# A change to a kernel

A Trainium2 kernel in Tile for eight cores. Each change is traced through the code before it is run; then its result is given, and at the end why.

## The inputs

From the reference program:

~~~python
kernel_name = 'mk_adj_preln_d2_adj_r2_1636cf'
~~~

The reference program's inputs, by name, type and shape, before any split over the cores:

~~~text
x: bfloat16 [4096, 128]
adj: bfloat16 [4096, 4096]
L0_gnn_embed: bfloat16 [128, 128]
L0_gnn_layer: bfloat16 [256, 128]
L0_gnn_embed_bias: bfloat16 [128]
L0_gnn_layer_bias: bfloat16 [128]
L1_gnn_weight: bfloat16 [128, 128]
L1_gnn_bias: bfloat16 [128]
~~~

## The kernel

This version passes the check below.

~~~python
import contextlib
import ml_dtypes
import numpy as np
import concourse.bass as bass
from concourse import mybir
F32 = mybir.dt.float32
BF16 = mybir.dt.bfloat16
U16 = mybir.dt.uint16
I32 = mybir.dt.int32
U32 = mybir.dt.uint32
AF = mybir.ActivationFunctionType
OP = mybir.AluOpType
AX = mybir.AxisListType
GROUPS = [list(range(8))]
LN_EPS = 1e-5
EPS = 1e-7
MAX_TANH = float(np.float32(1.0 - 1e-6))
MAX_TANH2 = float(np.float32(np.float64(np.float32(1.0 - 1e-6)) ** 2))
STEP = 640.0
BIG = 262144.0
SIGN = 32768.0
TINY = 1e-30
NEG_MIN = float(np.finfo(np.float32).min)
def input_shard_spec():
    c8 = ("core_a", "core_b", "hbm")
    return {"x": (c8, None), "adj": (c8, None)}
def bq(ap, n=128):
    return ap.unsqueeze(2).to_broadcast([128, 4, n])
def bf2(ap):
    return ap.unsqueeze(1).to_broadcast([128, 2, 4])
def bf(ap):
    return ap.unsqueeze(1).to_broadcast([128, 4, ap.shape[-1]])
def kernel(tc, ins, outs):
    nc = tc.nc
    V, S, G, T = nc.vector, nc.scalar, nc.gpsimd, nc.tensor
    x, adj = ins["x"], ins["adj"]
    out = outs[0]
    bf16 = ml_dtypes.bfloat16
    ident_np = np.eye(128, dtype=np.float32)
    tri_np = np.triu(np.full((128, 128), STEP, np.float32), 1) + BIG * ident_np
    const_d = nc.inline_tensor(np.concatenate([ident_np, tri_np], axis=1).astype(bf16), name="const_mats")
    p = np.arange(128)
    digit_np = np.where(p[:, None] // 16 == np.arange(8)[None, :], (p % 16 + 1)[:, None], 0)
    before_np = (p[:, None] < p[None, :]).astype(np.float32)
    limit_np = np.tile(np.repeat([32, 64, 96, 224, 384], 4), (128, 1))
    packed = np.stack([np.where(p < 96, 1, 3), np.where(p < 96, 2, 3), 4 + p // 32], axis=1)
    slot_np = (packed[:, :, None] == np.arange(8)).astype(np.float32).reshape(128, 24)
    const2_np = np.concatenate([digit_np, before_np, np.ones((128, 128)), limit_np, slot_np], axis=1)
    rows = [np.arange(1, 385), np.arange(129, 225), np.arange(1, 33), np.arange(1, 97), np.arange(33, 65)] + [np.arange(1, 33)] * 4
    count_np = np.concatenate(rows)
    count_d = nc.inline_tensor(np.tile(count_np, (128, 1)).astype(np.uint16), name="const_count")
    const2_d = nc.inline_tensor(const2_np.astype(np.float32).astype(bf16), name="const_rank")
    tab = nc.dram_tensor("pool_table", [4097, 128], BF16)
    with contextlib.ExitStack() as st:
        pool = st.enter_context(tc.sbuf_pool(name="sb", bufs=1))
        rot = st.enter_context(tc.sbuf_pool(name="rot", bufs=6))
        mkp = st.enter_context(tc.sbuf_pool(name="mkp", bufs=8))
        ps = st.enter_context(tc.psum_pool(name="ps", bufs=1))
        def sb(name, shape, dt=F32):
            return pool.tile(shape, dt, name=name)
        xs = sb("xs", [128, 4, 128], BF16)
        nc.sync.dma_start(out=xs[:], in_=x[:, :].rearrange("(p q) f -> p q f", q=4))
        cm = sb("cm", [128, 256], BF16)
        nc.scalar.dma_start(out=cm[:], in_=const_d[:, :])
        ident, tri = cm[:, 0:128], cm[:, 128:256]
        we = sb("we", [128, 128], BF16)
        nc.scalar.dma_start(out=we[:], in_=ins["L0_gnn_embed"][:, :])
        b1 = sb("b1", [128, 128], BF16)
        G.dma_start(out=b1[:], in_=ins["L0_gnn_embed_bias"][:].partition_broadcast(128))
        an = [pool.tile([128, 4, 512], BF16, tag=f"an{c}", name=f"an{c}") for c in range(8)]
        adjr = adj[:, :].rearrange("(p q) j -> p q j", q=4)
        for c in range(8):
            nc.sync.dma_start(out=an[c][:], in_=adjr[:, :, c * 512 : (c + 1) * 512])
        wl = sb("wl", [128, 2, 128], BF16)
        b2 = sb("b2", [128, 128], BF16)
        b3 = sb("b3", [128, 1], BF16)
        wg = sb("wg", [128, 128], BF16)
        cm2 = sb("cm2", [128, 308], BF16)
        digit, before, ones2 = cm2[:, 0:8], cm2[:, 8:136], cm2[:, 136:264]
        limit, slot = cm2[:, 264:284], cm2[:, 284:308]
        count = sb("count", [128, 768], U16)
        ones16 = sb("ones16", [128, 16], BF16)
        V.memset(ones16[:], 1.0)
        ones = ones16[:, 0:1]
        ex = sb("ex", [128, 4])
        V.memset(ex[:], -0.5)
        nbig = sb("nbig", [128, 1])
        V.memset(nbig[:], -(BIG - SIGN))
        nsign = sb("nsign", [128, 1])
        V.memset(nsign[:], -SIGN)
        epsc = sb("epsc", [128, 1])
        V.memset(epsc[:], LN_EPS)
        zrow = sb("zrow", [1, 128], BF16)
        V.memset(zrow[:], 0.0)
        accd = sb("accd", [128, 512], BF16)
        at = sb("at", [128, 32, 512], BF16)
        w16 = sb("w16", [128, 32, 512], U16)
        uid = [0]
        def sc(shape=(128, 4)):
            uid[0] += 1
            return pool.tile(list(shape), F32, name=f"sc{uid[0]}")
        def tt(in0, in1, op, shape=(128, 4)):
            o = sc(shape)
            V.tensor_tensor(out=o[:], in0=in0, in1=in1, op=op)
            return o
        def ts(in0, s1, op0, s2=None, op1=None):
            o = sc()
            if op1 is None:
                V.tensor_scalar(out=o[:], in0=in0, scalar1=s1, scalar2=None, op0=op0)
            else:
                V.tensor_scalar(out=o[:], in0=in0, scalar1=s1, scalar2=s2, op0=op0, op1=op1)
            return o
        def stt(in0, s, in1, op0, op1):
            o = sc()
            V.scalar_tensor_tensor(out=o[:], in0=in0, scalar=s, in1=in1, op0=op0, op1=op1)
            return o
        def rowstats(src, mv, q):
            st6 = sc((128, 6))
            V.bn_stats(out=st6[:], in_=src)
            V.bn_aggr(out=mv[:, q], in_=st6[:])
        def rowstats4(srcs, mv):
            st6 = sc((128, 4, 6))
            for q in range(4):
                V.bn_stats(out=st6[:, q], in_=srcs[q])
            for q in range(4):
                V.bn_aggr(out=mv[:, q], in_=st6[:, q])
        def gather(tags, name, srcs):
            dsts = [pool.tile([128, 8, 256], BF16, tag=tags[k], name=f"{name}_{k}") for k in range(2)]
            with tc.collective(replica_groups=GROUPS, shared_outs=[d[:] for d in dsts], sems=2) as cc:
                incs = [
                    cc.remote_dma_broadcast_einops(dsts[k][:], srcs[k][:].rearrange("p q f -> p (q f)"), remote_sem=cc.sems[k], repeat="R p f -> S p R f")
                    for k in range(2)
                ]
                for k in range(2):
                    cc.wait_inc(cc.sems[k], incs[k], acquire=[dsts[k][:]])
            return dsts
        half_tiles = [4 * r + q for half in range(2) for r in range(8) for q in (2 * half, 2 * half + 1)]
        def block(gs, t):
            r, q = divmod(t, 4)
            return gs[q // 2][:, r, (q % 2) * 128 : (q % 2 + 1) * 128]
        def bias_col(w, b, name):
            junk = pool.tile([128, 128], F32, tag="jk", name=name + "_j")
            col = sb(name + "_c", [128, 1])
            V.scalar_tensor_tensor(out=junk[:], in0=w, scalar=1.0, in1=b[:], op0=OP.mult, op1=OP.mult, accum_out=col[:])
            colb = sb(name + "_cb", [128, 1], BF16)
            V.tensor_copy(out=colb[:], in_=col[:])
            return colb
        def sumsq(b, name):
            junk = pool.tile([128, 128], F32, tag="jk", name=name + "_j")
            col = sb(name, [128, 1])
            V.scalar_tensor_tensor(out=junk[:], in0=b[:], scalar=1.0, in1=b[:], op0=OP.mult, op1=OP.mult, accum_out=col[:])
            colp = sb(name + "p", [128, 1])
            V.tensor_scalar(out=colp[:], in0=col[:], scalar1=1.0, scalar2=None, op0=OP.add)
            return col, colp
        def root(src, power):
            lg = sc()
            S.activation(lg[:], src, AF.Ln)
            res = []
            for pw in power:
                o = sc()
                S.activation(o[:], lg[:], AF.Exp, scale=pw)
                res.append(o)
            return res
        def decay(v):
            e = sc()
            S.activation(e[:], v, AF.Exp, scale=-2.0)
            return e
        def bias_cols(y2, y2p, name):
            a1 = sb(name, [128, 1])
            V.tensor_scalar(out=a1[:], in0=y2[:], scalar1=-2.0, scalar2=2.0, op0=OP.mult, op1=OP.add)
            return y2, y2p, a1
        def mob_pre(rgg, gb, cols):
            rg2 = stt(gb, 2.0, rgg[:], OP.mult, OP.mult)
            a0 = ts(rg2[:], cols[1][:], OP.add)
            a2 = ts(rg2[:], -1.0, OP.mult, cols[1][:], OP.add)
            return rg2, a0, a2
        def mob(E, rgg, pre, cols, norm=False):
            rg2, a0, a2 = pre
            y2, y2p, a1 = cols
            t = tt(a2[:], E[:], OP.mult)
            u = ts(E[:], -1.0, OP.mult, 1.0, OP.add)
            e1 = ts(E[:], 1.0, OP.add)
            dp = stt(t[:], a1[:], E[:], OP.add, OP.mult)
            ug2 = tt(u[:], rg2[:], OP.mult)
            ec = stt(e1[:], EPS, e1[:], OP.mult, OP.mult)
            D = tt(dp[:], a0[:], OP.add)
            if norm:
                z = stt(e1[:], y2[:], ug2[:], OP.mult, OP.add)
                uu = tt(u[:], u[:], OP.mult)
            else:
                zz = stt(e1[:], y2p[:], ug2[:], OP.mult, OP.add)
                ur = tt(u[:], rgg[:], OP.mult)
            dc = tt(D[:], ec[:], OP.max)
            if norm:
                qe = tt(z[:], e1[:], OP.mult)
            else:
                urz = tt(ur[:], zz[:], OP.mult)
            rd = sc()
            V.reciprocal(rd[:], dc[:])
            w2 = None
            if norm:
                qq = tt(qe[:], uu[:], OP.add)
                be = stt(E[:], 4.0, rd[:], OP.mult, OP.mult)
                r2 = tt(rd[:], rd[:], OP.mult)
                qd = tt(qq[:], D[:], OP.mult)
                zz = stt(e1[:], y2p[:], ug2[:], OP.mult, OP.add)
                w2 = tt(qd[:], r2[:], OP.mult)
                ur = tt(u[:], rgg[:], OP.mult)
                low = ts(w2[:], EPS * EPS, OP.max)
                clw = ts(w2[:], EPS * EPS, OP.max, MAX_TANH2, OP.min)
                urz = tt(ur[:], zz[:], OP.mult)
                w2 = (low, clw)
            else:
                be = stt(E[:], 4.0, rd[:], OP.mult, OP.mult)
            al = tt(urz[:], rd[:], OP.mult)
            return al, be, w2
        tr_count = [0]
        def at_tr(n, _=None):
            r, u = divmod(n, 2)
            tag = "tp" if tr_count[0] % 5 in (0, 3) else "xr"
            tr_count[0] += 1
            tpa = ps.tile([128, 1024], BF16, tag=tag, bufs=2 if tag == "tp" else 3, name="tpa")
            for v in range(2):
                for q in range(4):
                    src = an[r][:, q].rearrange("p (k s) -> p s k", s=4)[:, 2 * u + v]
                    T.transpose(tpa[:, v * 512 + q * 128 : v * 512 + (q + 1) * 128], src, ident)
            return tpa
        def at_ev(n, tpa, eng):
            dst = at[:, 2 * n : 2 * n + 2].rearrange("p t i -> p (t i)")
            if eng == "a":
                S.copy(dst, tpa[:])
            else:
                V.tensor_copy(out=dst, in_=tpa[:])
        smc = ps.tile([128, 256], F32, tag="sm", bufs=1, name="smc")
        cnt = smc[:, 16:144].rearrange("p (q t) -> p q t", q=4)
        mks = {}
        def mask(r):
            mk = mkp.tile([128, 4, 512], BF16, name="mk")
            V.tensor_scalar(
                out=mk[:].rearrange("p t i -> p (t i)"),
                in0=at[:, 4 * r : 4 * r + 4].rearrange("p t i -> p (t i)"),
                scalar1=0.0, scalar2=None, op0=OP.not_equal,
            )
            mks[r] = mk
        xrs = {}
        def rank_mm(t, tag="xr"):
            mk = mks[t // 4]
            xr = ps.tile([128, 512], F32, tag=tag, bufs=3 if tag == "xr" else 1, name="xr")
            T.matmul(xr[:], lhsT=tri, rhs=mk[:, t % 4], start=True, stop=True)
            for q in range(4):
                n = min(16, 32 - t)
                T.matmul(cnt[:, q, t : t + n], lhsT=mk[:, t % 4, q * 128 : (q + 1) * 128], rhs=ones16[:, 0:n], start=True, stop=True)
            xrs[t] = xr
        def rank_ev(t, eng):
            xr = xrs.pop(t)
            if eng == "a":
                S.activation(w16[:, t], xr[:], AF.Relu, bias=nbig[:])
            else:
                V.tensor_scalar(out=w16[:, t], in0=xr[:], scalar1=BIG - SIGN, scalar2=0.0, op0=OP.subtract, op1=OP.max)
        m1 = {}
        def first_mask(r, eng=None, lo=0, hi=4):
            if r not in m1:
                m1[r] = pool.tile([128, 4, 512], BF16, tag=f"an{r}", name=f"m1_{r}")
            src, dst = w16[:, 4 * r : 4 * r + 4], m1[r][:]
            if eng is S:
                for v in range(lo, hi, 2):
                    sq = pool.tile([128, 1024], BF16, tag="t1", name="sq")
                    S.activation(sq[:].rearrange("p (t i) -> p t i", t=2), src[:, v : v + 2], AF.Square, bias=nsign[:])
                    S.activation(dst[:, v : v + 2], sq[:].rearrange("p (t i) -> p t i", t=2), AF.Relu, bias=1.0, scale=-1.0)
            elif eng is None:
                V.tensor_scalar(
                    out=dst[:, lo:hi].rearrange("p t i -> p (t i)"), in0=src[:, lo:hi].rearrange("p t i -> p (t i)"),
                    scalar1=SIGN, scalar2=None, op0=OP.is_equal,
                )
            else:
                for v in range(lo, hi):
                    eng.tensor_scalar(out=dst[:, v], in0=src[:, v], scalar1=SIGN, scalar2=None, op0=OP.is_equal)
        cds_ps = []
        def codes(t):
            if not cds_ps:
                for k in range(2):
                    cds_ps.append(ps.tile([128, 2, 256], F32, tag="tp", bufs=2, name=f"cd{k}"))
            r, qj = divmod(t, 4)
            for q in range(4):
                n = min(32, 8 * (8 - r))
                dst = cds_ps[q // 2][:, q % 2].rearrange("p (o s) -> p o s", s=4)[:, 8 * r : 8 * r + n, qj]
                T.matmul(dst, lhsT=w16[:, t, q * 128 : (q + 1) * 128].bitcast(BF16), rhs=cm2[:, 0:n], start=True, stop=True)
        queue = list(range(32))
        order = []
        def fill_mm(k=1, tag="xr"):
            for _ in range(k):
                if queue:
                    t = queue.pop(0)
                    rank_mm(t, tag)
                    order.append(t)
        pending_codes = []
        def fill_ev(eng):
            if order:
                t = order.pop(0)
                rank_ev(t, eng)
                pending_codes.append(t)
        def fill_codes(keep=2):
            while len(pending_codes) > keep:
                codes(pending_codes.pop(0))
        PE, ACT, DVE = mybir.EngineType.PE, mybir.EngineType.Activation, mybir.EngineType.DVE
        with tc.manual_schedule(engines={PE, ACT, DVE, mybir.EngineType.Pool}):
            S.preload_act_table_set("natural_log_exp_and_others")
            h = sb("h", [128, 4, 128], BF16)
            sqj = sb("sqj", [128, 4, 128])
            mv, s2u, gg, rs, rs2 = sc((128, 4, 2)), sc(), sc(), sc(), sc()
            rowstats4([xs[:, q] for q in range(4)], mv)
            for q in range(4):
                V.tensor_scalar(out=h[:, q], in0=xs[:, q], scalar1=mv[:, q, 0:1], scalar2=0.0, op0=OP.subtract, op1=OP.max)
                S.activation(sqj[:, q], h[:, q], AF.Square, accum_out=s2u[:, q : q + 1])
            vpe = ts(mv[:, :, 1], LN_EPS, OP.add)
            G.tensor_tensor(out=rs[:], in0=vpe[:], in1=ex[:], op=OP.pow)
            tp = ps.tile([128, 512], BF16, tag="acc", bufs=1, name="tp")
            for q in range(4):
                T.transpose(tp[:, q * 128 : (q + 1) * 128], h[:, q], ident)
            hT = pool.tile([128, 512], BF16, tag="hT", name="hT")
            V.tensor_copy(out=hT[:], in_=tp[:])
            V.reciprocal(rs2[:], vpe[:])
            junk = ps.tile([128, 512], F32, tag="acc", bufs=1, name="junk")
            def keep_warm(k):
                for _ in range(k):
                    T.matmul(junk[:, 0:256], lhsT=ident, rhs=cm[:, 0:256], start=True, stop=True)
            g = ps.tile([128, 4, 128], F32, tag="w", bufs=1, name="g")
            for q in range(4):
                T.matmul(g[:, q], lhsT=hT[:, q * 128 : (q + 1) * 128], rhs=we[:], start=True, stop=True)
            ta0 = at_tr(0)
            ta1 = at_tr(1)
            s2h = tt(s2u[:], rs2[:], OP.mult)
            lo = ts(s2h[:], EPS * EPS, OP.max)
            cl = ts(s2h[:], EPS * EPS, OP.max, MAX_TANH2, OP.min)
            l1, l2 = sc(), sc()
            (rn,) = root(lo[:], (-0.5,))
            S.activation(l2[:], cl[:], AF.Ln, bias=1.0, scale=-1.0)
            n = stt(rn[:], 1.0 / MAX_TANH, cl[:], OP.max, OP.mult)
            for q in range(4):
                S.activation(sqj[:, q], g[:, q], AF.Square, accum_out=gg[:, q : q + 1])
                if q == 1:
                    S.activation(l1[:], n[:], AF.Ln, bias=1.0)
            eb = bias_col(we[:], b1, "eb")
            ycols = bias_cols(*sumsq(b1, "y1"), "y1a")
            for q in range(4):
                T.matmul(smc[:, q : q + 1], lhsT=hT[:, q * 128 : (q + 1) * 128], rhs=eb[:], start=True, stop=True)
            ta2 = at_tr(2)
            keep_warm(3)
            ggc = ts(gg[:], TINY, OP.max)
            rtg, rgg = root(ggc[:], (0.5, -0.5))
            kr = tt(rn[:], rs[:], OP.mult)
            ta = stt(l2[:], -0.5, l1[:], OP.mult, OP.add)
            tk = tt(ta[:], kr[:], OP.mult)
            ta3 = at_tr(3)
            keep_warm(3)
            nv = tt(tk[:], rtg[:], OP.mult)
            eg = decay(nv[:])
            at_ev(0, ta0, "a")
            at_ev(1, ta1, "a")
            pre = mob_pre(rgg, smc[:, 0:4], ycols)
            ta4 = at_tr(4)
            keep_warm(8)
            ta5 = at_tr(5)
            keep_warm(8)
            ta6 = at_tr(6)
            keep_warm(8)
            al, be, (low, clw) = mob(eg, rgg, pre, ycols, norm=True)
            l1w, l2w = sc(), sc()
            t1 = pool.tile([128, 4, 128], F32, tag="t1", name="t1")
            t2 = pool.tile([128, 4, 128], F32, tag="t2", name="t2")
            lgw, rnw = sc(), sc()
            for q in (0, 1):
                S.activation(t2[:, q], b1[:], AF.Copy, scale=be[:, q : q + 1])
            S.activation(lgw[:], low[:], AF.Ln)
            S.activation(l2w[:], clw[:], AF.Ln, bias=1.0, scale=-1.0)
            S.activation(rnw[:], lgw[:], AF.Exp, scale=-0.5)
            for q in (2, 3):
                S.activation(t2[:, q], b1[:], AF.Copy, scale=be[:, q : q + 1])
            for q in range(4):
                V.scalar_tensor_tensor(out=t1[:, q], in0=g[:, q], scalar=al[:, q : q + 1], in1=t2[:, q], op0=OP.mult, op1=OP.add)
                if q == 1:
                    nw = stt(rnw[:], 1.0 / MAX_TANH, clw[:], OP.max, OP.mult)
            S.activation(l1w[:], nw[:], AF.Ln, bias=1.0)
            tw = stt(l2w[:], -0.5, l1w[:], OP.mult, OP.add)
            rl = tt(rnw[:], tw[:], OP.mult)
            v0 = [pool.tile([128, 2, 128], BF16, tag=f"v0_{k}", name=f"v0_{k}") for k in range(2)]
            for q in range(4):
                if q % 2:
                    S.activation(v0[q // 2][:, q % 2], t1[:, q], AF.Copy, scale=rl[:, q : q + 1])
                else:
                    V.tensor_scalar(out=v0[q // 2][:, q % 2], in0=t1[:, q], scalar1=rl[:, q : q + 1], scalar2=None, op0=OP.mult)
            g0 = gather(("ga0", "ga1"), "g0", v0)
            G.dma_start(out=wl[:], in_=ins["L0_gnn_layer"][:, :].rearrange("(c k) f -> k c f", c=2))
            G.dma_start(out=b2[:], in_=ins["L0_gnn_layer_bias"][:].partition_broadcast(128))
            G.dma_start(out=b3[:], in_=ins["L1_gnn_bias"][:].unsqueeze(1))
            G.dma_start(out=cm2[:], in_=const2_d[:, :])
            G.dma_start(out=wg[:], in_=ins["L1_gnn_weight"][:, :])
            G.dma_start(out=count[:], in_=count_d[:, :])
            G.dma_start(out=tab[0:1, :], in_=zrow[:])
            mt = ps.tile([128, 512], F32, tag="acc", bufs=1, name="mt")
            ahead = [2, 3, 4, 5, 6]
            tas = dict(zip(ahead, (ta2, ta3, ta4, ta5, ta6)))
            waiting = [8, 10, 7, 12, 9, 14, 11, 13, 15]
            steps = ahead + waiting
            for k, n in enumerate(steps[:10]):
                at_ev(n, tas.pop(n), "a" if k % 5 in (1, 3) else "v")
                if waiting:
                    m = waiting.pop(0)
                    tas[m] = at_tr(m)
            hq1 = sb("hq1", [128, 4, 128])
            ss1 = sc()
            rest = steps[10:]
            for k, t in enumerate(half_tiles):
                T.matmul(mt[:], lhsT=block(g0, t), rhs=at[:, t], start=(k == 0), stop=(k == 31))
                if k in (1, 4, 7, 10) and rest:
                    n = rest.pop(0)
                    at_ev(n, tas.pop(n), "a" if len(rest) % 2 else "v")
                if k == 12:
                    l1b = bias_col(wl[:, 0], b2, "l1b")
                    l2b = bias_col(wl[:, 1], b2, "l2b")
                    zcols = bias_cols(*sumsq(b2, "y2"), "y2a")
                    for r in range(8):
                        mask(r)
                if k == 14:
                    for q in range(4):
                        T.matmul(smc[:, 4 + q : 5 + q], lhsT=hT[:, q * 128 : (q + 1) * 128], rhs=l1b[:], start=True, stop=True)
                    hq1p = ps.tile([128, 4, 128], F32, tag="w", bufs=1, name="hq1p")
                    for q in range(4):
                        T.matmul(hq1p[:, q], lhsT=hT[:, q * 128 : (q + 1) * 128], rhs=wl[:, 0], start=True, stop=True)
                    for q in range(4):
                        S.activation(hq1[:, q], hq1p[:, q], AF.Copy, scale=rs[:, q : q + 1])
                if k in (16, 18, 20, 22, 24, 26):
                    fill_mm()
                    fill_ev("a")
            fill_mm(2)
            gl1 = tt(smc[:, 4:8], rs[:], OP.mult)
            mT = pool.tile([128, 512], BF16, tag="mT", name="mT")
            msq = pool.tile([128, 512], BF16, tag="msq", name="msq")
            S.activation(msq[:], mt[:], AF.Square)
            S.copy(mT[:], mt[:])
            junk = ps.tile([128, 512], F32, tag="acc", bufs=1, name="junk2")
            fill_ev("a")
            for q in range(4):
                T.matmul(smc[:, 8 + q : 9 + q], lhsT=msq[:, q * 128 : (q + 1) * 128], rhs=ones, start=True, stop=True)
            mc = ts(smc[:, 8:12], TINY, OP.max)
            fill_ev("v")
            rootm, rm = root(mc[:], (0.5, -0.5))
            mq = ps.tile([128, 4, 128], F32, tag="w", bufs=1, name="mq")
            for q in range(4):
                T.matmul(mq[:, q], lhsT=mT[:, q * 128 : (q + 1) * 128], rhs=wl[:, 1], start=True, stop=True)
            for q in range(4):
                T.matmul(smc[:, 12 + q : 13 + q], lhsT=mT[:, q * 128 : (q + 1) * 128], rhs=l2b[:], start=True, stop=True)
            gbm = sc()
            V.tensor_copy(out=gbm[:], in_=smc[:, 12:16])
            fill_mm(3)
            keep_warm(4)
            em = decay(rootm[:])
            fill_ev("a")
            fill_mm(1)
            keep_warm(4)
            fill_ev("a")
            fill_mm(1)
            keep_warm(9)
            t1 = pool.tile([128, 4, 128], F32, tag="t1", name="t1b")
            t2 = pool.tile([128, 4, 128], F32, tag="t2", name="t2b")
            qv = sb("qv", [128, 4, 128])
            gg2 = sc()
            def qvec(q):
                V.scalar_tensor_tensor(out=qv[:, q], in0=mq[:, q], scalar=ram[:, q : q + 1], in1=hq1[:, q], op0=OP.mult, op1=OP.add)
            e1m = ts(em[:], 1.0, OP.add)
            um = ts(em[:], -1.0, OP.mult, 1.0, OP.add)
            rem = sc()
            V.reciprocal(rem[:], e1m[:])
            urm = tt(um[:], rm[:], OP.mult)
            thm = tt(um[:], rem[:], OP.mult)
            ram = tt(urm[:], rem[:], OP.mult)
            th2 = tt(thm[:], thm[:], OP.mult)
            qvec(0)
            nc2 = tt(th2[:], s2h[:], OP.add)
            gb2 = tt(gbm[:], ram[:], OP.mult)
            loc = ts(nc2[:], EPS * EPS, OP.max)
            clc = ts(nc2[:], EPS * EPS, OP.max, MAX_TANH2, OP.min)
            l1c, l2c, lgc, rnc = sc(), sc(), sc(), sc()
            S.activation(lgc[:], loc[:], AF.Ln)
            S.activation(l2c[:], clc[:], AF.Ln, bias=1.0, scale=-1.0)
            S.activation(rnc[:], lgc[:], AF.Exp, scale=-0.5)
            qvec(1)
            qvec(2)
            for q in (0, 1):
                S.activation(t2[:, q], qv[:, q], AF.Square, accum_out=gg2[:, q : q + 1])
            ncl = stt(rnc[:], 1.0 / MAX_TANH, clc[:], OP.max, OP.mult)
            S.activation(l1c[:], ncl[:], AF.Ln, bias=1.0)
            fill_ev("a")
            qvec(3)
            for q in (2, 3):
                V.scalar_tensor_tensor(out=t1[:, q], in0=qv[:, q], scalar=1.0, in1=qv[:, q], op0=OP.mult, op1=OP.mult, accum_out=gg2[:, q : q + 1])
            tcn = stt(l2c[:], -0.5, l1c[:], OP.mult, OP.add)
            ggq = ts(gg2[:], TINY, OP.max)
            rtq, rgq = root(ggq[:], (0.5, -0.5))
            tkc = tt(tcn[:], rnc[:], OP.mult)
            gb2 = tt(gb2[:], gl1[:], OP.add)
            nv2 = tt(tkc[:], rtq[:], OP.mult)
            eq = decay(nv2[:])
            pre2 = mob_pre(rgq, gb2[:], zcols)
            alz, bez, _ = mob(eq, rgq, pre2, zcols)
            for k in range(10):
                fill_mm()
                fill_ev("a")
                if k >= 2:
                    fill_codes(len(pending_codes) - 2)
            x1 = sb("x1", [128, 4, 128])
            h1 = [pool.tile([128, 2, 128], BF16, tag=f"v0_{k}", name=f"h1_{k}") for k in range(2)]
            mv1 = sc((128, 4, 2))
            G.tensor_scalar(out=t1[:, 3], in0=b2[:], scalar1=bez[:, 3:4], scalar2=None, op0=OP.mult)
            G.tensor_tensor(out=t1[:, 3], in0=t1[:, 3], in1=xs[:, 3], op=OP.add)
            for q in range(3):
                V.scalar_tensor_tensor(out=t1[:, q], in0=b2[:], scalar=bez[:, q : q + 1], in1=xs[:, q], op0=OP.mult, op1=OP.add)
            for q in range(4):
                V.scalar_tensor_tensor(out=x1[:, q], in0=qv[:, q], scalar=alz[:, q : q + 1], in1=t1[:, q], op0=OP.mult, op1=OP.add)
            rowstats4([x1[:, q] for q in range(4)], mv1)
            lg1, rs1 = sc(), sc()
            S.activation(lg1[:], mv1[:, :, 1], AF.Ln, bias=epsc[:])
            S.activation(rs1[:], lg1[:], AF.Exp, scale=-0.5)
            for q in (0, 2):
                V.tensor_scalar(out=t1[:, q], in0=x1[:, q], scalar1=mv1[:, q, 0:1], scalar2=0.0, op0=OP.subtract, op1=OP.max)
            nmr = stt(mv1[:, :, 0], -1.0, rs1[:], OP.mult, OP.mult)
            for q in (0, 2):
                V.tensor_scalar(out=h1[q // 2][:, q % 2], in0=t1[:, q], scalar1=rs1[:, q : q + 1], scalar2=None, op0=OP.mult)
                S.activation(h1[q // 2][:, q % 2 + 1], x1[:, q + 1], AF.Relu, bias=nmr[:, q + 1 : q + 2], scale=rs1[:, q + 1 : q + 2])
            g1 = gather(("gb0", "gb1"), "g1", h1)
            k = 0
            while queue or order:
                fill_mm()
                fill_ev("v" if k % 2 else "a")
                k += 1
                if queue:
                    fill_codes()
            ut = ps.tile([128, 512], F32, tag="acc", bufs=1, name="ut")
            for k, t in enumerate(half_tiles):
                T.matmul(ut[:], lhsT=block(g1, t), rhs=at[:, t], start=(k == 0), stop=(k == 31))
                if k in (3, 5, 7):
                    fill_codes((7 - k) // 2)
            cds = pool.tile([128, 4, 256], F32, tag="cds", name="cds")
            S.activation(cds[:, 0:2], cds_ps[0][:], AF.Copy, scale=-(2.0**122))
            S.activation(cds[:, 2:4], cds_ps[1][:], AF.Copy, scale=-(2.0**122))
            cmx = sb("cmx", [128, 4, 32])
            V.tensor_copy(out=cmx[:], in_=cnt)
            some = sb("some", [128, 4, 32])
            for r in (4, 5):
                first_mask(r, G)
            deg, nonempty = sc(), sc()
            mx1 = sc((128, 1))
            V.tensor_scalar(out=some[:], in0=cmx[:], scalar1=1.0, scalar2=None, op0=OP.min)
            V.tensor_reduce(out=deg[:], in_=cmx[:], axis=AX.X, op=OP.add)
            V.tensor_reduce(out=nonempty[:], in_=some[:], axis=AX.X, op=OP.add)
            V.tensor_reduce(out=mx1[:], in_=cmx[:], axis=AX.XY, op=OP.max)
            b3f = sb("b3f", [128, 1])
            V.tensor_copy(out=b3f[:], in_=b3[:])
            degb = ts(deg[:], 0.0, OP.is_equal, NEG_MIN, OP.mult)
            for r in range(4):
                first_mask(r)
            x1d = sb("x1d", [128, 4, 128])
            G.tensor_tensor(out=x1d[:], in0=x1[:], in1=bq(degb[:]), op=OP.add)
            mx8 = sb("mx8", [128, 32])
            ix8 = sb("ix8", [128, 32], U32)
            for q in range(4):
                V.max(out=mx8[:, q * 8 : q * 8 + 8], in_=cds[:, q])
            for q in range(4):
                V.max_index(out=ix8[:, q * 8 : q * 8 + 8], in_max=mx8[:, q * 8 : q * 8 + 8], in_values=cds[:, q])
            mi = sb("mi", [128, 32], I32)
            V.tensor_copy(out=mi[:], in_=mx8[:])
            ix3 = sb("ix3", [128, 32], U32)
            V.tensor_scalar(out=ix3[:], in0=ix8[:], scalar1=3, scalar2=None, op0=OP.bitwise_and)
            base = sb("base", [128, 32])
            V.tensor_scalar(out=base[:], in0=ix8[:], scalar1=16.0, scalar2=-3.0, op0=OP.mult, op1=OP.add)
            dg = sb("dg", [128, 5, 32], I32)
            for k in range(5):
                V.tensor_scalar(out=dg[:, k], in0=mi[:], scalar1=5 * k, scalar2=31, op0=OP.logical_shift_right, op1=OP.bitwise_and)
            V.scalar_tensor_tensor(out=base[:], in0=ix3[:], scalar=-15.0, in1=base[:], op0=OP.mult, op1=OP.add)
            cand = sb("cand", [128, 5, 32])
            V.scalar_tensor_tensor(out=cand[:], in0=dg[:], scalar=4.0, in1=base[:].unsqueeze(1).to_broadcast([128, 5, 32]), op0=OP.mult, op1=OP.add)
            V.scalar_tensor_tensor(out=cand[:], in0=dg[:], scalar=0.0, in1=cand[:], op0=OP.is_gt, op1=OP.mult)
            J = sb("J", [128, 4, 8])
            for q in range(4):
                V.max(out=J[:, q], in_=cand[:, :, q * 8 : q * 8 + 8])
            has = sb("has", [128, 4, 8])
            V.tensor_scalar(out=has[:], in0=J[:], scalar1=0.0, scalar2=None, op0=OP.is_gt)
            ind = sb("ind", [128, 5, 4], BF16)
            V.tensor_copy(out=ind[:, 0], in_=has[:, :, 4])
            for k in range(4):
                V.tensor_tensor(out=ind[:, k + 1], in0=has[:, :, 3 - k], in1=has[:, :, 4 - k], op=OP.subtract)
            jh = sb("jh", [128, 4, 2, 8], BF16)
            V.tensor_copy(out=jh[:, :, 0], in_=J[:])
            V.tensor_tensor(out=jh[:, :, 1], in0=J[:], in1=jh[:, :, 0], op=OP.subtract)
            pos = smc[:, 144:164]
            indf = ind[:].rearrange("p c q -> p (c q)")
            T.matmul(pos, lhsT=before, rhs=indf, start=True, stop=False)
            for k in range(19):
                T.matmul(smc[:, 145 + k : 164], lhsT=ones2, rhs=indf[:, k : k + 1].to_broadcast([128, 19 - k]), start=False, stop=(k == 18))
            later = tt(deg[:], nonempty[:], OP.subtract)
            found = sc()
            V.tensor_reduce(out=found[:], in_=has[:], axis=AX.X, op=OP.add)
            pp = sc((128, 20))
            V.scalar_tensor_tensor(out=pp[:], in0=pos, scalar=1.0, in1=indf, op0=OP.add, op1=OP.mult)
            pe = sc()
            V.tensor_reduce(out=pe[:], in_=pp[:].rearrange("p (c q) -> p q c", c=5), axis=AX.X, op=OP.add)
            X = sb("X", [128, 4, 768], BF16)
            for q in range(4):
                V.tensor_scalar(out=X[:, q], in0=count[:], scalar1=pe[:, q : q + 1], scalar2=None, op0=OP.is_equal)
            fl = sb("fl", [128, 29])
            V.tensor_tensor(out=fl[:, 9:29], in0=pp[:], in1=limit, op=OP.is_gt)
            V.tensor_tensor(out=fl[:, 0:4], in0=found[:], in1=later[:], op=OP.not_equal)
            V.tensor_scalar(out=fl[:, 4:8], in0=mx8[:].rearrange("p (q k) -> p q k", q=4)[:, :, 0], scalar1=float(2**24), scalar2=None, op0=OP.is_ge)
            V.tensor_scalar(out=fl[:, 8:9], in0=mx1[:], scalar1=6.0, scalar2=None, op0=OP.is_gt)
            f1b = sb("f1b", [128, 1], BF16)
            V.tensor_reduce(out=f1b[:], in_=fl[:], axis=AX.X, op=OP.max)
            first_mask(6)
            uT = pool.tile([128, 512], BF16, tag="mT", name="uT")
            pT = pool.tile([128, 512], BF16, tag="msq", name="pT")
            pr = [sb(f"pr{k}", [128, 256], BF16) for k in range(2)]
            prw = pool.tile([128, 512], BF16, tag="hT", name="prw")
            zps, pts = [], []
            for hf in range(2):
                hs = slice(hf * 256, (hf + 1) * 256)
                S.copy(uT[:, hs], ut[:, hs])
                zp = ps.tile([128, 256], F32, tag="w" if hf == 0 else "xr", bufs=1 if hf == 0 else 3, name="zp")
                T.matmul(zp[:], lhsT=wg[:], rhs=uT[:, hs], start=True, stop=True)
                zps.append(zp)
            for hf in range(2):
                hs = slice(hf * 256, (hf + 1) * 256)
                S.activation(pT[:, hs], zps[hf][:], AF.Relu, bias=b3f[:])
                pt = ps.tile([128, 256], BF16, tag="xr", bufs=3, name="pt")
                for q in range(2):
                    T.transpose(pt[:, q * 128 : (q + 1) * 128], pT[:, hf * 256 + q * 128 : hf * 256 + (q + 1) * 128], ident)
                pts.append(pt)
            for hf in range(2):
                S.copy(pr[hf][:], pts[hf][:])
            for hf in range(2):
                S.copy(prw[:, hf * 256 : (hf + 1) * 256], pr[hf][:])
            table = tab[1:4097, :].rearrange("(R p q) f -> p R (q f)", R=8, q=4)
            g2 = [pool.tile([128, 8, 256], BF16, tag=f"ga{k}", name=f"g2_{k}") for k in range(2)]
            with tc.collective(replica_groups=GROUPS, shared_outs=[g2[0][:], table, g2[1][:]], sems=3) as cc:
                incs = []
                for dst, src, sem in ((g2[0][:], pr[0][:], 0), (table, prw[:], 1), (g2[1][:], pr[1][:], 2)):
                    incs.append(cc.remote_dma_broadcast_einops(dst, src, remote_sem=cc.sems[sem], repeat="R p f -> S p R f"))
                for dst, sem in ((g2[0][:], 0), (table, 1), (g2[1][:], 2)):
                    cc.wait_inc(cc.sems[sem], incs[sem], acquire=[dst])
            junk = ps.tile([128, 512], F32, tag="acc", bufs=1, name="junk3")
            keep_warm(5)
            XT = sb("XT", [128, 3, 512], BF16)
            xtp = [ps.tile([128, 512], BF16, tag="xr", bufs=3, name="xtp") for _ in range(3)]
            for q in range(4):
                for e in range(3):
                    T.transpose(xtp[e][:, q * 128 : (q + 1) * 128], X[:, q, e * 128 : (e + 1) * 128], ident)
            for e in range(3):
                S.copy(XT[:, e], xtp[e][:])
            pk = ps.tile([128, 6, 16], F32, tag="w", bufs=1, name="pk")
            for e in range(6):
                for q in range(4):
                    T.matmul(pk[:, e], lhsT=X[:, q, e * 128 : (e + 1) * 128], rhs=jh[:, q].rearrange("p a k -> p (a k)"), start=(q == 0), stop=(q == 3))
            T.matmul(smc[:, 244:245], lhsT=ones2, rhs=f1b[:], start=True, stop=True)
            keep_warm(5)
            first_mask(7)
            jcs = sc((128, 6, 16))
            V.tensor_copy(out=jcs[:], in_=pk[:])
            okb = sc((128, 1))
            V.tensor_scalar(out=okb[:], in0=smc[:, 244:245], scalar1=0.0, scalar2=None, op0=OP.is_equal)
            V.tensor_tensor(out=jcs[:, :, 0:8], in0=jcs[:, :, 0:8], in1=jcs[:, :, 8:16], op=OP.add)
            idxc = sb("idxc", [128, 3, 2], I32)
            idxp = sb("idxp", [128, 3], I32)
            jsel = sc((128, 3, 8))
            jsum = sc((128, 3))
            V.scalar_tensor_tensor(out=jsel[:], in0=jcs[:, 3:6, 0:8], scalar=okb[:], in1=slot.rearrange("p (a k) -> p a k", a=3), op0=OP.mult, op1=OP.mult)
            V.tensor_reduce(out=jsum[:], in_=jsel[:], axis=AX.X, op=OP.add)
            V.tensor_copy(out=idxp[:], in_=jsum[:])
            V.tensor_scalar(out=idxc[:], in0=jcs[:, 0:3, 0:2], scalar1=okb[:], scalar2=None, op0=OP.mult)
            nok = sc((128, 1))
            V.tensor_scalar(out=nok[:], in0=okb[:], scalar1=-1.0, scalar2=1.0, op0=OP.mult, op1=OP.add)
            mx1b = sb("mx1b", [128, 1], BF16)
            V.tensor_tensor(out=mx1b[:], in0=mx1[:], in1=nok[:], op=OP.mult)
            def fetch(name, idx):
                dst = sb(name, [128, 128], BF16)
                G.indirect_dma_start(out=dst[:], out_offset=None, in_=tab[:, :], in_offset=bass.IndirectOffsetOnAxis(ap=idx, axis=0))
                return dst
            def first_mm(t, tag, bufs):
                w = ps.tile([128, 512], F32, tag=tag, bufs=bufs, name="pw")
                r, q = divmod(t, 4)
                T.matmul(w[:], lhsT=g2[q // 2][:, r, (q % 2) * 128 : (q % 2 + 1) * 128], rhs=m1[r][:, q], start=True, stop=True)
                return w
            def pool_max(a, b, n):
                a, b = a[0:n].bitcast(U16), b[0:n].bitcast(U16)
                G.tensor_tensor(out=a, in0=a, in1=b, op=OP.max)
            todo = list(half_tiles)
            gpm = sb("gpm", [128, 64], BF16)
            gpm4 = sb("gpm4", [128, 32], BF16)
            f7 = fetch("f7", idxp[:, 2:3])
            f5 = fetch("f5", idxp[:, 0:1])
            f6 = fetch("f6", idxp[:, 1:2])
            f0 = fetch("f0", idxc[:, 0, 0:1])
            f4 = fetch("f4", idxc[:, 0, 1:2])
            f1 = fetch("f1", idxc[:, 1, 0:1])
            f2 = fetch("f2", idxc[:, 2, 0:1])
            pairs = {}
            def vmax(o, i):
                V.tensor_tensor(out=o, in0=i, in1=o, op=OP.max)
            def pair(n):
                pairs[n] = rot.tile([128, 1024], BF16, tag="cp", name="cp")
                for v in range(2):
                    w = first_mm(todo.pop(0), "xr", 3)
                    S.copy(pairs[n][:, v * 512 : (v + 1) * 512], w[:])
            def single(first=False):
                w = first_mm(todo.pop(0), "tp", 2)
                if first:
                    V.tensor_copy(out=accd[:], in_=w[:])
                else:
                    vmax(accd[:], w[:])
            def fold(n):
                vmax(pairs[1][:], pairs[n][:])
            pair(1)
            single(True)
            single()
            pair(2)
            pair(3)
            fold(2)
            single()
            pair(4)
            fold(3)
            mxt = ps.tile([1, 128], BF16, tag="acc", bufs=1, name="mxt")
            T.transpose(mxt[:], mx1b[:], ident)
            mxi = sb("mxi", [1, 1], I32)
            V.tensor_reduce(out=mxi[:], in_=mxt[:], axis=AX.X, op=OP.max)
            single()
            pair(5)
            fold(4)
            single()
            pair(6)
            fold(5)
            single()
            pair(7)
            fold(6)
            single()
            pair(8)
            fold(7)
            pair(9)
            single()
            fold(8)
            gpt = ps.tile([128, 3, 128], BF16, tag="acc", bufs=1, name="gpt")
            for e, src in enumerate((f7, f5, f6)):
                T.transpose(gpt[:, e], src[:], ident)
            V.tensor_copy(out=gpm[:].rearrange("f (a e) -> f a e", a=2), in_=gpt[:, 1:3, 96:128])
            V.tensor_reduce(out=gpm4[:], in_=gpt[:, 0].rearrange("f (s e) -> f e s", s=4), axis=AX.X, op=OP.max)
            pair(10)
            pool_max(pairs[9], pairs[10], 128)
            V.tensor_tensor(out=gpm[:, 0:32], in0=gpm[:, 0:32], in1=gpm4[:], op=OP.max)
            pair(11)
            gpb = ps.tile([64, 128], BF16, tag="acc", bufs=1, name="gpb")
            T.transpose(gpb[:], gpm[:], ident)
            V.tensor_tensor(out=f0[0:64], in0=gpb[:], in1=f0[0:64], op=OP.max)
            pool_max(f0, f6, 96)
            pool_max(f0, f4, 128)
            pool_max(f1, f5, 96)
            pair(12)
            low, high = pairs[1][:, 0:512], pairs[1][:, 512:1024]
            fold(11)
            vmax(accd[:], pairs[12][:, 0:512])
            vmax(low, high)
            vmax(accd[:], pairs[12][:, 512:1024])
            vmax(low, pairs[9][:, 0:512])
            vmax(accd[:], pairs[9][:, 512:1024])
            et = ps.tile([128, 512], F32, tag="w", bufs=1, name="et")
            for e, src in enumerate((f0, f1, f2)):
                T.matmul(et[:], lhsT=src[:], rhs=XT[:, e], start=(e == 0), stop=(e == 2))
            for src in (low, et):
                for hf in range(2):
                    hs = slice(hf * 256, (hf + 1) * 256)
                    vmax(accd[:, hs], src[:, hs])
        thr = sb("thr", [128, 1])
        V.memset(thr[:], SIGN + STEP)
        nmax = nc.values_load(mxi[0:1, 0:1], min_val=0, max_val=128)
        with tc.If(nmax > 1):
            with tc.For_i(1, nmax, 1):
                for t in range(32):
                    mr = rot.tile([128, 512], BF16, tag="cp", name="mr")
                    V.tensor_scalar(out=mr[:], in0=w16[:, t], scalar1=thr[:], scalar2=None, op0=OP.is_equal)
                    w = ps.tile([128, 512], F32, tag="xr", bufs=3, name="pw2")
                    T.matmul(w[:], lhsT=block(g2, t), rhs=mr[:], start=True, stop=True)
                    V.tensor_tensor(out=accd[:], in0=w[:], in1=accd[:], op=OP.max)
                V.tensor_scalar(out=thr[:], in0=thr[:], scalar1=STEP, scalar2=None, op0=OP.add)
        outr = out[:, :].rearrange("(r p q) f -> p r q f", r=8, q=4)
        ogs = []
        os_ = []
        for hf in range(2):
            fp = ps.tile([128, 2, 128], BF16, tag="tp", bufs=2, name="fp")
            for q in range(2):
                T.transpose(fp[:, q], accd[:, (2 * hf + q) * 128 : (2 * hf + q + 1) * 128], ident)
            o = sb(f"o{hf}", [128, 2, 128], BF16)
            V.tensor_tensor(out=o[:], in0=fp[:], in1=x1d[:, 2 * hf : 2 * hf + 2], op=OP.add)
            os_.append(o)
            ogs.append(pool.tile([128, 8, 256], BF16, tag=("gb0", "gb1")[hf], name=f"og{hf}"))
        with tc.collective(replica_groups=GROUPS, shared_outs=[ogs[0][:], ogs[1][:]], sems=2) as cc:
            incs = [
                cc.remote_dma_broadcast_einops(ogs[k][:], os_[k][:].rearrange("p q f -> p (q f)"), remote_sem=cc.sems[k], repeat="R p f -> S p R f")
                for k in range(2)
            ]
            for k in range(2):
                cc.wait_inc(cc.sems[k], incs[k], acquire=[ogs[k][:]])
        for hf in range(2):
            nc.sync.dma_start(out=outr[:, :, 2 * hf : 2 * hf + 2], in_=ogs[hf][:].rearrange("p r (q f) -> p r q f", q=2))
~~~

## The check

Each version is built for the chip and then run in the instruction-level simulator with its race detector on. The run must end, and the outputs must be finite and agree with the reference within bounds. A version can fail by a data race, a semaphore race, a deadlock, NaN or inf, wrong values, a read of memory that it has not written, or a refusal by the build. The simulator fills memory that was never written with NaN and refuses most reads of bytes that still belong to an earlier tile. Tile gives a tile its slot at its first write; tiles of one tag take their slots in the order in which the code first writes them, while other ready work may be reordered; a deadlock over slots is found when the kernel is built. The race detector takes semaphore waits and drains, with what follows from them, as order. Queue order serves between TensorE's matmuls and transposes, except in the row-tile case below; on another engine it does not order a compute instruction's write after an earlier compute instruction's read, whatever the distance. It also counts as data races, when nothing orders them, two engines on one PSUM bank and 32-partition quadrant, reads included; two matmuls from different row tiles of one tiling mode into one bank and quadrant; and two Pool instructions in which different Q7 cores both read or both write the same 16 partitions, the cores being counted from each operand's start partition. A wait on an engine's compute instruction covers its earlier compute instructions. Most reads of SBUF or PSUM bytes last written under another tensor's name are refused, padding included.

## Change 1, to the kernel above

~~~diff
--- before.py
+++ after.py
@@ -742,60 +742,77 @@
             pair(8)
             fold(7)
             pair(9)
-            single()
-            fold(8)
             gpt = ps.tile([128, 3, 128], BF16, tag="acc", bufs=1, name="gpt")
             for e, src in enumerate((f7, f5, f6)):
                 T.transpose(gpt[:, e], src[:], ident)
             V.tensor_copy(out=gpm[:].rearrange("f (a e) -> f a e", a=2), in_=gpt[:, 1:3, 96:128])
             V.tensor_reduce(out=gpm4[:], in_=gpt[:, 0].rearrange("f (s e) -> f e s", s=4), axis=AX.X, op=OP.max)
-            pair(10)
-            pool_max(pairs[9], pairs[10], 128)
+            single()
             V.tensor_tensor(out=gpm[:, 0:32], in0=gpm[:, 0:32], in1=gpm4[:], op=OP.max)
-            pair(11)
-            gpb = ps.tile([64, 128], BF16, tag="acc", bufs=1, name="gpb")
-            T.transpose(gpb[:], gpm[:], ident)
-            V.tensor_tensor(out=f0[0:64], in0=gpb[:], in1=f0[0:64], op=OP.max)
-            pool_max(f0, f6, 96)
-            pool_max(f0, f4, 128)
-            pool_max(f1, f5, 96)
-            pair(12)
-            low, high = pairs[1][:, 0:512], pairs[1][:, 512:1024]
-            fold(11)
-            vmax(accd[:], pairs[12][:, 0:512])
-            vmax(low, high)
-            vmax(accd[:], pairs[12][:, 512:1024])
-            vmax(low, pairs[9][:, 0:512])
-            vmax(accd[:], pairs[9][:, 512:1024])
-            et = ps.tile([128, 512], F32, tag="w", bufs=1, name="et")
-            for e, src in enumerate((f0, f1, f2)):
-                T.matmul(et[:], lhsT=src[:], rhs=XT[:, e], start=(e == 0), stop=(e == 2))
-            for src in (low, et):
-                for hf in range(2):
-                    hs = slice(hf * 256, (hf + 1) * 256)
-                    vmax(accd[:, hs], src[:, hs])
+            fold(8)
         thr = sb("thr", [128, 1])
         V.memset(thr[:], SIGN + STEP)
         nmax = nc.values_load(mxi[0:1, 0:1], min_val=0, max_val=128)
         with tc.If(nmax > 1):
             with tc.For_i(1, nmax, 1):
                 for t in range(32):
-                    mr = rot.tile([128, 512], BF16, tag="cp", name="mr")
+                    mr = pool.tile([128, 512], BF16, tag="cds", name="mr")
                     V.tensor_scalar(out=mr[:], in0=w16[:, t], scalar1=thr[:], scalar2=None, op0=OP.is_equal)
-                    w = ps.tile([128, 512], F32, tag="xr", bufs=3, name="pw2")
+                    w = ps.tile([128, 512], F32, tag="w", bufs=1, name="pw2")
                     T.matmul(w[:], lhsT=block(g2, t), rhs=mr[:], start=True, stop=True)
                     V.tensor_tensor(out=accd[:], in0=w[:], in1=accd[:], op=OP.max)
                 V.tensor_scalar(out=thr[:], in0=thr[:], scalar1=STEP, scalar2=None, op0=OP.add)
+        with tc.manual_schedule(engines={PE, ACT, DVE, mybir.EngineType.Pool}):
+            pair(10)
+            pool_max(pairs[9], pairs[10], 128)
+            pair(11)
+            gpb = ps.tile([64, 128], BF16, tag="acc", bufs=1, name="gpb")
+            T.transpose(gpb[:], gpm[:], ident)
+            V.tensor_tensor(out=f0[0:64], in0=gpb[:], in1=f0[0:64], op=OP.max)
+            pair(12)
+            pool_max(f0, f6, 96)
+            pool_max(f0, f4, 128)
+            pool_max(f1, f5, 96)
+            def half(n, hs):
+                return pairs[n][:].rearrange("p (v c) -> p v c", v=2)[:, :, hs]
+            def scattered(hs, tag):
+                e3 = ps.tile([128, 256], F32, tag=tag, bufs=1, name="e3")
+                for e, src in enumerate((f0, f1, f2)):
+                    T.matmul(e3[:], lhsT=src[:], rhs=XT[:, e, hs], start=(e == 0), stop=(e == 2))
+                return e3
+            h0, h1 = slice(0, 256), slice(256, 512)
+            def joins(hs):
+                low, o = half(1, hs), accd[:, hs]
+                vmax(o, half(12, hs)[:, 0])
+                vmax(low[:, 0], low[:, 1])
+                vmax(o, half(12, hs)[:, 1])
+                vmax(low[:, 0], half(9, hs)[:, 0])
+                vmax(o, half(9, hs)[:, 1])
+            vmax(half(1, h0), half(11, h0))
+            joins(h0)
+            vmax(half(1, h1), half(11, h1))
+            vmax(accd[:, h0], half(1, h0)[:, 0])
+            vmax(accd[:, h1], half(12, h1)[:, 0])
+            vmax(accd[:, h0], scattered(h0, "w")[:])
+            vmax(half(1, h1)[:, 0], half(1, h1)[:, 1])
+            vmax(accd[:, h1], half(12, h1)[:, 1])
+            os_ = []
+            def finish(hf):
+                fp = ps.tile([128, 2, 128], BF16, tag="tp", bufs=2, name="fp")
+                for q in range(2):
+                    T.transpose(fp[:, q], accd[:, (2 * hf + q) * 128 : (2 * hf + q + 1) * 128], ident)
+                o = sb(f"o{hf}", [128, 2, 128], BF16)
+                V.tensor_tensor(out=o[:], in0=fp[:], in1=x1d[:, 2 * hf : 2 * hf + 2], op=OP.add)
+                os_.append(o)
+            finish(0)
+            vmax(half(1, h1)[:, 0], half(9, h1)[:, 0])
+            vmax(accd[:, h1], half(9, h1)[:, 1])
+            vmax(accd[:, h1], scattered(h1, "acc")[:])
+            vmax(accd[:, h1], half(1, h1)[:, 0])
+            finish(1)
         outr = out[:, :].rearrange("(r p q) f -> p r q f", r=8, q=4)
         ogs = []
-        os_ = []
         for hf in range(2):
-            fp = ps.tile([128, 2, 128], BF16, tag="tp", bufs=2, name="fp")
-            for q in range(2):
-                T.transpose(fp[:, q], accd[:, (2 * hf + q) * 128 : (2 * hf + q + 1) * 128], ident)
-            o = sb(f"o{hf}", [128, 2, 128], BF16)
-            V.tensor_tensor(out=o[:], in0=fp[:], in1=x1d[:, 2 * hf : 2 * hf + 2], op=OP.add)
-            os_.append(o)
             ogs.append(pool.tile([128, 8, 256], BF16, tag=("gb0", "gb1")[hf], name=f"og{hf}"))
         with tc.collective(replica_groups=GROUPS, shared_outs=[ogs[0][:], ogs[1][:]], sems=2) as cc:
             incs = [
~~~

### Trace

Step 1. The diff, in order.
- In the first `manual_schedule` block, the `gpt` transposes, the `gpm` copy and the `gpm4` reduce now precede the last `single()`. The `gpm` max and `fold(8)` then end the block. Tags: acc, tp, cp.
- `pair(10)` to `pair(12)`, the `pool_max` calls, `gpb` and the joins leave that block.
- The `If`/`For_i` region now runs before them. `mr` moves from rot tag cp to pool tag cds, and `pw2` from xr to w.
- A second `manual_schedule` block holds the moved work, split into column halves. `et` becomes two `e3` tiles [128, 256] F32, tags w and acc. The output stage (`fp` in tp, `o0`/`o1`, `os_`) moves inside it.
- The final loop keeps only the `ogs` allocation.

Step 2. Does `todo` still cover 32 tiles exactly once? `pair` pops two and `single` pops one. Pairs 1 to 12 take 24. The singles are two after `pair(1)`, one after `fold(2)`, one after the `mxi` reduce, one each after `fold(4)`, `fold(5)` and `fold(6)`, and the moved one: 8. The total is 32. The moved `single()` still follows `pair(9)`, so every pop gives the same t as before.

Step 3. Can the reordered tail of the first block stall over slots? `gpt` takes acc after `mxt`, whose reader `V.tensor_reduce(out=mxi[:]...` is earlier on DVE. The last `single()` needs one of two tp slots, and its earlier holders end at earlier `vmax` calls. PE order is pair 9, `gpt`, single. DVE order is `gpm` copy, `gpm4`, `vmax`, `gpm` max, `fold(8)`. Each DVE instruction waits only on DVE, PE or ACT work issued before it, or on the gathers of f7, f5 and f6. No cycle arises.

Step 4. cp slots: six. Pairs 1 to 6 fill them. Pair 7 follows `fold(2)`, pair 8 `fold(3)`, pair 9 `fold(4)`, pair 10 `fold(5)`, pair 11 `fold(6)` and pair 12 `fold(7)`; all these folds lie in the first block. Pairs 1 and 9 stay live across the `If`. In the old text `mr` would have competed for cp with live pairs; now it asks for cds instead, so the live pairs keep their slots.

Step 5. Is cds free and large enough? `cds` is [128, 4, 256] F32, 4096 bytes a partition; `mr` needs 1024. The last readers of `cds` are the `V.max_index` calls, all before the region. `mr` is fully written by `V.tensor_scalar(out=mr[:]...` before the matmul reads it. With one buffer, trip t=1 waits for the matmul of t=0, a matmul that needs only `mr`, `g2` and the w slot. The w slot is released by the accd max of the previous t. For t=0, t=16 and t=31 the chain is the same and linear.

Step 6. PSUM tag w: the holders are `g`, `hq1p`, `mq`, `zp`, `pk`, then `pw2`, then `e3`. `pk` is last read by `V.tensor_copy(out=jcs[:], in_=pk[:])`, before the region. The bank count stays tp 2, xr 3, acc 1, w 1, sm 1, which is 8. If the region is skipped, `e3` follows `pk`; if taken, it follows the last `pw2`. Its first write is a matmul with `start=(e == 0)`. The Trainium skill's PSUM page states that such a matmul clears the bank's written bits on its quadrants and overwrites, so leftover `pw2` bits do no harm.

Step 7. Are the values moved over the region complete? `accd` holds eight singles on entry. The loop changes it only by max with a product of nonnegative pooled values, and max commutes with the later joins. `w16`, `g2` and `thr` are written before the loop and not altered by the moved code. `nmax` comes from `mxi`, computed in the first block. f0, f1, f2 and f4 are gathered before the region and first read after it. Those DMA completions now cross a conditional; Tile generates the waits, and the printed lines contain no manual semaphore for them.

Step 8. Second block, column half h0 = 0:256. `half(n, hs)` has shape [128, 2, 256].
- Pair 1 takes the max with pair 11 in both v.
- `joins(h0)` puts 12 v0, 12 v1 and 9 v1 into accd. It puts v1 and 9 v0 into pair 1 v0.
- Then accd takes pair 1 v0 and `scattered(h0, "w")`.

Pairs 2 to 8 are already folded into pair 1, and pair 10 into pair 9 by `pool_max(pairs[9], pairs[10], 128)`. Every contribution is present before `finish(0)`.

Step 9. Half h1 = 256:512. Pair 1 takes 11. accd takes 12 v0. Pair 1 v0 takes v1. accd takes 12 v1. After `finish(0)`, pair 1 v0 takes 9 v0, and accd takes 9 v1, `scattered(h1, "acc")` and pair 1 v0. Then `finish(1)` runs. Nothing is missing.

Step 10. Could `finish(0)` read accd while DVE writes it? `fp` for hf=0 reads columns 0 to 255; the DVE writes beside it go to 256 to 511. The bytes are disjoint, and the writes of columns 0 to 255 are tracked dependencies of the transposes. `finish(1)` transposes columns 256 to 511 after the last `vmax` there.

Step 11. Scattered rows: f0 takes `gpb` on DVE, then f6 and f4 on Pool; f1 takes f5 on Pool. The Pool calls follow `pair(12)` in text, but Pool needs nothing from it. Both `scattered` calls read f0, f1 and f2 after these. Every `pool_max` operand starts at partition 0, so each Q7 core keeps its own 16 partitions in successive calls.

Step 12. The acc tag: `gpb` is read by the DVE max into f0, and `e3` for h1 comes later on PE. The `fp` tiles take tp after the singles' readers. Does PE order close a cycle? PE runs pairs 10, 11, `gpb`, 12, `scattered(h0)`, `fp` 0, `scattered(h1)`, `fp` 1. DVE reads them in that order.

Step 13. Operands: each `vmax` takes at most one PSUM input (`e3`), the other being accd. `o` reads `fp` from PSUM and x1d from SBUF. Pool touches only SBUF. All DVE inputs start at partition 0. An `e3` row is 1024 bytes, inside a bank.

Step 14. Names: `half` hides no global use, because `half_tiles` is already built. `h1` is rebound after its gather was issued. `os_` is assigned before the collective uses it. `PE`, `ACT` and `DVE` remain bound.

Step 15. Nothing found fails on the printed lines. The riskiest new access is `e3` in tag w after a conditional `pw2`; the matmul with `start=(e == 0)` and Tile's slot release close it. The remaining doubt is the live pairs and gathers crossing the conditional, and a second manual block after it. The forecast is a pass.

Verdict before the run: it passes the check (chance of passing: 80 in 100).

### Result

The version passed the check.

## Why change 1 passed

A near version deadlocked:

~~~text
concourse.bass_interp.DeadlockException: Deadlock detected!
Tile mr_1587 (needed by I-1574, BassTileConditionalBlock from kernel.py::756) is waiting for a slot of tag 'cp' of pool 'rot' (bufs=6); only 2 of that tag's slots are held (by cp_1452, cp_1539), but this control-flow block can't start until as many are free as its body uses.
If the tiles on a line above must be live at the same time, raise bufs= for their tag or give some of them another tag.
Core 0, ins I-1752, InstMatmult from kernel.py::688 deadlocked waiting for instruction I-1745, InstMatmult from kernel.py::762 to start in instruction I-1752
[cut]
~~~

From that version to this one (the hunks that bear on the fault; one other is left out):

~~~diff
--- before.py
+++ after.py
@@ -757,7 +757,7 @@
             with tc.For_i(1, nmax, 1):
                 for t in range(32):
-                    mr = rot.tile([128, 512], BF16, tag="cp", name="mr")
+                    mr = pool.tile([128, 512], BF16, tag="cds", name="mr")
                     V.tensor_scalar(out=mr[:], in0=w16[:, t], scalar1=thr[:], scalar2=None, op0=OP.is_equal)
-                    w = ps.tile([128, 512], F32, tag="xr", bufs=3, name="pw2")
+                    w = ps.tile([128, 512], F32, tag="w", bufs=1, name="pw2")
                     T.matmul(w[:], lhsT=block(g2, t), rhs=mr[:], start=True, stop=True)
                     V.tensor_tensor(out=accd[:], in0=w[:], in1=accd[:], op=OP.max)
~~~

The place most open to breakage is the `If` region, which now stands between producers and consumers of `cp` tiles. On entry two pairs are still live: `pairs[1]`, the running fold, and `pairs[9]`. Both are next read in the second block, by `half(1, ...)`, `half(9, ...)` and `pool_max(pairs[9], pairs[10], 128)`.

The deciding rule comes from the message: a control-flow block cannot start until as many slots of a tag are free as its body needs for the tiles that it allocates. In the near version `mr` used `cp`, which has 6 slots. Two were held, by `cp_1452` and `cp_1539`, likely pairs 1 and 9, so 4 were free; the 32 `mr` tiles likely make the body ask for all 6. Those two are released only by work after the block, so the wait closes on itself while building.

This version takes `mr` from `tag="cds"`. `cds` is last read by `V.max_index`, before the region, so its one slot is free. `pw2` moves to `tag="w"`, whose last holder `pk` ends at `V.tensor_copy(out=jcs[:], in_=pk[:])`; the message does not blame `xr`, its old tag.

In the passing kernel `mr` also used `cp`, but every pair was folded into `accd` before the `If`.

On a chip. No chip run of this version is shown, and a pass in the simulator leaves that open.

The trace in hindsight. The deciding evidence is in steps 4, 5 and 6: live pairs 1 and 9, `cds` free, `w` free. They do not state the block-wide slot rule, so the risk was closed only in part.

Step 4 is false in "In the old text `mr` would have competed for cp with live pairs": there no pair was live at the `If`.

Step 12 is false in "DVE reads them in that order": pair 10 goes through ACT to Pool, and DVE reads `gpb` before pair 11.

Step 15 names `e3` as riskiest; the near version's run shows the `mr` slots were. Its doubt about live pairs and gathers crossing the conditional is settled for the checker by the pass. Step 7 rests on Tile generating the waits.

To carry over. When work is moved past a Tile `If` or loop, list which tiles stay live across it and check, tag by tag, that enough slots remain free for everything the body allocates.
